# A change to a kernel

A Trainium2 kernel in Tile. Each change is traced through the code before it is run; then its result is given, and at the end why.

## The inputs

From the reference program:

~~~python
kernel_name = 'mk_adaln_d2_jaxref_r4_88abc0'
~~~

The reference program's inputs, by name, type and shape:

~~~text
L0_attn_hidden_states: float32 [16, 512, 256]
L0_attn_Wq: float32 [256, 256]
L0_attn_Wk: float32 [256, 256]
L0_attn_Wv: float32 [256, 256]
L0_attn_Wlr: float32 [32, 256]
L0_attn_Wg: float32 [256, 256]
L0_attn_Wo: float32 [256, 256]
L0_attn_cq: float32 [256, 4]
L0_attn_ck: float32 [256, 4]
L0_attn_cv: float32 [256, 4]
L0_attn_W_in_init: float32 [1, 4, 16, 16]
L0_attn_W_out_init: float32 [1, 4, 16, 16]
L0_attn_ln_g: float32 [16]
L0_attn_ln_b: float32 [16]
L0_ffn_U1: float32 [256, 64]
L0_ffn_V1: float32 [64, 1024]
L0_ffn_b1: float32 [1024]
L0_ffn_U2: float32 [1024, 64]
L0_ffn_V2: float32 [64, 256]
L0_ffn_b2: float32 [256]
L0_c: float32 [16, 256]
L0_wmod: float32 [256, 1536]
L1_attn_w_attn: float32 [768, 256]
L1_attn_w_proj: float32 [256, 256]
L1_ffn_W_r: float32 [256, 256]
L1_ffn_W_k: float32 [256, 256]
L1_ffn_W_v: float32 [256, 256]
L1_ffn_mu_r: float32 [256]
L1_ffn_mu_k: float32 [256]
L1_c: float32 [16, 256]
L1_wmod: float32 [256, 1536]
~~~

## The kernel

This version passes the check below. Parts that the changes do not touch are left out, as marked.

~~~python
import math
from contextlib import ExitStack
import numpy as np
import concourse.bass as bass
import concourse.tile as tile
from concourse import mybir
from concourse._compat import with_exitstack
F32 = mybir.dt.float32
BF16 = mybir.dt.bfloat16
AF = mybir.ActivationFunctionType
ALU = mybir.AluOpType
AX = mybir.AxisListType
PSUM = bass.MemoryType.PSUM
P = 128
B, T, C = 16, 512, 256
H, D, R = 16, 16, 4
CH = 16
TB = 128
NC = TB // CH
HB = 8
G = 4
NH = B // HB
NU = NH * (T // TB)
PT = 32
NPC = TB // PT
CPP = PT // CH
WIN, NGLOB = 64, 4
NKEY = WIN + TB
NS = 4
F, RANK = 1024, 64
EPS = 1e-5
FAR = -(2.0**100)
GELU_C = 0.044715
GELU_K = math.sqrt(2.0 / math.pi)
SIG_FLOOR = 40.0
def fast_weights_constants():
    first = (np.arange(R * D * CH) % CH != 0).astype(np.float32)
    both = np.zeros((P, P + R * D * CH), np.float32)
    both[:, :P] = np.eye(P, dtype=np.float32)
    both[:, P:] = first[None, :]
    return both
def attention_masks():
    q = np.tile(np.arange(WIN), 2)[:, None]
    j = np.arange(TB)[None, :]
    inner = (j > q) & (j <= q + WIN)
    first0 = j <= q
    first1 = inner | (j < NGLOB)
    seen = [inner, first0, first1]
    m = np.concatenate([*seen, *(s.T for s in seen)], 1)
    return np.ascontiguousarray(np.where(m, 0.0, FAR).astype(np.float32))
def parity_scales():
    ch = np.arange(P)
    even = (ch // D) % 2 == 0
    s = 1.0 / math.sqrt(D)
    group, slot = ch // 32, ch % 32
    sel = np.repeat(-(slot[:, None] == np.arange(NS)[None, :]).astype(np.float32)[:, :, None], P, 2)
    k2, pair, _ = np.unravel_index(np.arange(32), (2, 4, NGLOB))
    selg = np.stack(
        [(group[:, None] == pair) & (slot[:, None] == 2 * k2 + blk) for blk in range(2)], 1
    ).astype(np.float32)
    ones_g = np.zeros((P, C), np.float32)
    ones_g[:32] = (np.arange(C) // 32)[None, :] == (4 * k2 + pair)[:, None]
    parts = [
        np.stack([even * s, ~even * s, even, ~even], 1),
        group[:, None] == np.arange(4)[None, :],
        sel.reshape(P, -1),
        -selg.reshape(P, -1),
        ones_g,
        np.ones((P, 32)),
    ]
    return np.ascontiguousarray(np.concatenate([p.astype(np.float32) for p in parts], 1))
@with_exitstack
def adaln_blocks(ctx: ExitStack, tc: tile.TileContext, a: dict, out: bass.AP):
    nc = tc.nc
    mul, add, sub = ALU.mult, ALU.add, ALU.subtract
    const = ctx.enter_context(tc.tile_pool(name="const", bufs=1))
    dram = ctx.enter_context(tc.tile_pool(name="dram", bufs=1, space=bass.MemoryType.DRAM))
    ps_w = ctx.enter_context(tc.tile_pool(name="ps_w", bufs=1, space=PSUM))
    ps = ctx.enter_context(tc.tile_pool(name="ps", bufs=7, space=PSUM))
    nc.scalar.preload_act_table_set("natural_log_exp_and_others")
    def ctile(shape, name):
        return const.tile(shape, F32, tag=name, name=name)
    def bank(name):
        return ps.tile([P, 512], F32, tag="bank", name=name)
    def t2k(name, shape=None):
        return work.tile(shape or [P, 512], F32, tag="t2k", name=name, bufs=6)
    def t4k(name, shape=None):
        return work.tile(shape or [P, 1024], F32, tag="t4k", name=name, bufs=3)
    blocks = ctile([P, P + R * D * CH], "blocks")
    nc.sync.dma_start(blocks, a["blocks"])
    ident, within = blocks[:, :P], blocks[:, P:]
    def weight(name, rows, cols):
        t = ctile([P, rows // P, cols], f"w_{name}")
        nc.sync.dma_start(t, a[name].rearrange("(k p) m -> p k m", p=P))
        return t
    def plain(name, shape):
        t = ctile(shape, f"c_{name}")
        nc.sync.dma_start(t, a[name])
        return t
    w_qkv = [weight(n, C, C) for n in ("WqT", "WkT", "WvT")]
    conv_w = []
    for n in ("cq", "ck", "cv"):
        t = ctile([P, 2, 4], f"w_{n}")
        nc.sync.dma_start(t, a[n].rearrange("(k p) j -> p k j", p=P))
        nc.vector.tensor_scalar(t[:, :, 3:4], t[:, :, 3:4], 1.0, None, add)
        conv_w.append(t)
    w_lr = weight("WlrT", C, 2 * H)
    w_g = weight("WgT", C, C)
    w_o = weight("WoT", C, C)
    ln_g = plain("ln_g", [P, 1])
    ln_b = plain("ln_b", [P, 1])
    w_u1 = weight("U1", C, RANK)
    w_v1 = plain("V1", [RANK, F])
    b1 = plain("b1", [P, F // P])
    w_u2 = weight("U2", F, RANK)
    w_v2 = plain("V2b", [RANK + 1, C])
    w_attn = weight("w_attnT", C, 3 * C)
    w_r = weight("W_rT", C, C)
    w_k = weight("W_kT", C, C)
    w_v = weight("W_vT", C, C)
    mu = plain("mu", [P, 2, 2])
    mu1 = ctile([P, 2, 2], "mu1")
    nc.vector.tensor_scalar(mu1, mu, -1.0, 1.0, mul, add)
    marks = plain("parity", [P, 8 + NS * P + 2 * 32 + C + 32])
    parity, rowgrp = marks[:, :4], marks[:, 4:8]
    sel = marks[:, 8 : 8 + NS * P].rearrange("p (s k) -> p s k", s=NS)
    selg = marks[:, 8 + NS * P : 8 + NS * P + 64].rearrange("p (n k) -> p n k", n=2)
    ones_g = marks[:32, 72 + NS * P : 72 + NS * P + C]
    ones = marks[:, 72 + NS * P + C :]
    masks = const.tile([P, 6, P], BF16, tag="masks", name="masks")
    ident_bf = const.tile([P, P], BF16, tag="ident_bf", name="ident_bf")
    nc.vector.tensor_copy(ident_bf, ident)
    w_proj = ctile([P, 2, 2, C], "w_proj")
    w_init = ctile([P, 2, R * D], "w_init")
    for b in range(HB):
        nc.sync.dma_start(w_init[b * H : (b + 1) * H], a["W_init"].rearrange("n (h x) -> h n x", h=H))
    mhalf = ctile([P, 1], "mhalf")
    nc.vector.memset(mhalf, -0.5)
    def rsqrt(x, n):
        nc.gpsimd.tensor_tensor(x, x, mhalf.to_broadcast([P, n]), ALU.pow)
    def log_sigmoid_tail(src, tmp):
        nc.scalar.activation(tmp, src, AF.Abs)
        nc.scalar.activation(tmp, tmp, AF.Exp, scale=-1.0)
        nc.scalar.activation(tmp, tmp, AF.Ln, bias=1.0)
    def sigmoid(src, tmp):
        log_sigmoid_tail(src, tmp)
        nc.vector.scalar_tensor_tensor(tmp, src, 0.0, tmp, ALU.min, sub)
        nc.scalar.activation(tmp, tmp, AF.Exp)
    gates = dram.tile([4, B, C], F32, tag="gates", name="gates")
    mods = []
    with tc.tile_pool(name="mod", bufs=1) as mp:
        masks_f = mp.tile([P, 6, P], F32, tag="masks_f", name="masks_f")
        nc.sync.dma_start(masks_f, a["masks"].rearrange("p (n k) -> p n k", n=6))
        nc.vector.tensor_copy(masks, masks_f)
        wp = mp.tile([P, 2, C], F32, tag="wp", name="wp")
        nc.sync.dma_start(wp, a["w_projT"].rearrange("(k p) m -> p k m", p=P))
        for par in range(2):
            nc.vector.tensor_scalar(w_proj[:, :, par, :], wp, parity[:, 2 + par : 3 + par], None, mul)
        for layer in range(2):
            cT = mp.tile([P, 2, B], F32, tag="cT", name=f"cT{layer}")
            nc.sync.dma_start(cT, a[f"c{layer}T"].rearrange("(k p) b -> p k b", p=P))
            sig = mp.tile([P, 2, B], F32, tag="sig", name=f"sig{layer}")
            sigmoid(cT, sig)
            nc.vector.tensor_tensor(cT, cT, sig, mul)
            wm = mp.tile([P, 2, 6 * C], F32, tag="wm", name=f"wm{layer}")
            nc.sync.dma_start(wm, a[f"wmod{layer}"].rearrange("(k p) m -> p k m", p=P))
            m = ctile([P, 4, 2, B], f"mod{layer}")
            pm = bank(f"pm{layer}")
            for n, part in enumerate((0, 1, 3, 4)):
                for half in range(2):
                    dst = pm[:, (2 * n + half) * B : (2 * n + half + 1) * B]
                    col = part * C + half * P
                    for k in range(2):
                        nc.tensor.matmul(
# ... lines 175 to 190 left out
            mag = mp.tile([B, 2 * C], F32, tag="mag", name=f"mag{layer}")
            nc.scalar.activation(mag, pg[:B, :], AF.Abs)
            nc.vector.tensor_scalar(mag, mag, 0.25, None, ALU.max)
            sgn = mp.tile([B, 2 * C], F32, tag="sgn", name=f"sgn{layer}")
# ... lines 195 to 210 left out
    def spill(name, shape):
        spilled[name] = dram.tile(shape, F32, tag=name, name=name)
        return spilled[name]
    stage = ctx.enter_context(tc.tile_pool(name="stage", bufs=2))
    work = ctx.enter_context(tc.tile_pool(name="work", bufs=2))
    rec = ctx.enter_context(tc.tile_pool(name="rec", bufs=2))
    def hidden(name, cols=TB):
        t = work.tile([P, 2 * G * (TB + 1)], F32, tag="hT", name=name, bufs=2)
        return t[:, : 2 * G * cols].rearrange("p (k b t) -> p k b t", k=2, b=G)
    def norm_T(x, g, layer, which, b0, tag, hT):
        m = mods[layer]
        mv = work.tile([P, G, 2], F32, tag="mv", name=f"mv_{tag}")
        for b in range(G):
            st = work.tile([P, 6], F32, tag="st", name=f"st_{tag}_{b}", bufs=4)
            nc.vector.bn_stats(st, x[:, b, :])
            nc.vector.bn_aggr(mv[:, b, :], st)
        rs = work.tile([P, G], F32, tag="rs", name=f"rs_{tag}")
        nc.gpsimd.tensor_scalar(rs, mv[:, :, 1], EPS, None, add)
        rsqrt(rs, G)
        for b2 in range(G // 2):
            pt = bank(f"pt_{tag}_{b2}")
            for n in range(2):
                b = 2 * b2 + n
                xn = work.tile([P, C], F32, tag="xn", name=f"xn_{tag}_{b}", bufs=2)
# ... lines 235 to 247 left out
    def load_gate(n, b, tag):
        gt = work.tile([P, 2, C], F32, tag="gate", name=f"gate_{tag}", bufs=2)
        src = gates[n, b : b + 2, :]
        nc.sync.dma_start(gt, src.partition_broadcast(P))
        return gt.rearrange("p b c -> p (b c)")
    def gated_residual(x, b2, po, gt, tag):
        up = t2k(f"up_{tag}")
        nc.vector.tensor_tensor(up, po, gt, mul)
        xs = x[:, 2 * b2 : 2 * b2 + 2, :].rearrange("p b c -> p (b c)")
        nc.gpsimd.tensor_tensor(xs, xs, up, add)
    def place(u):
        return u % NH, u // NH
    def load_x(u, g, name):
        half, tb = place(u)
        b0 = half * HB + g * G
        x = stage.tile([P, G, C], F32, tag="x", name=name, bufs=3)
        nc.sync.dma_start(x, a["x"][b0 : b0 + G, tb * TB : (tb + 1) * TB, :].rearrange("b t c -> t b c"))
        return x
    def prepare(u):
        half, tb = place(u)
# ... lines 268 to 272 left out
        for g in range(2):
# ... lines 274 to 288 left out
            for n in range(3):
                for k2 in range(2):
# ... lines 291 to 302 left out
                    xp = work.tile([P, G, TB + 3], F32, tag="xp", name=f"xp{tag}", bufs=2)
                    if tb == 0:
                        nc.gpsimd.memset(xp[:, :, 0:3], 0.0)
                    else:
                        nc.gpsimd.tensor_copy(xp[:, :, 0:3], tg)
                    nc.scalar.copy(xp[:, :, 3:], ppb)
                    if tb < T // TB - 1:
                        nc.gpsimd.tensor_copy(tg, xp[:, :, TB:])
                    y = t2k(f"y{tag}", [P, G, TB])
                    nc.scalar.activation(y, ppb, AF.Copy, scale=conv_w[n][:, k2, 3:4])
                    for j in range(3):
                        nc.vector.scalar_tensor_tensor(
                            y, xp[:, :, j : j + TB], conv_w[n][:, k2, j : j + 1], y, mul, add
                        )
                    s = t2k(f"s{tag}", [P, G, TB])
                    sigmoid(y, s)
                    nc.gpsimd.tensor_tensor(s, s, y, mul)
                    for pc in range(NPC):
                        nc.sync.dma_start(
                            spilled[f"{'qkv'[n]}{u}_{pc}"][gs, k2 * H // 2 : (k2 + 1) * H // 2].rearrange(
                                "b h d t -> (h d) b t"
                            ),
                            s[:, :, pc * PT : (pc + 1) * PT],
                        )
            gT = spill(f"gT{u}_{g}", [P, 2, G * TB])
# ... lines 328 to 336 left out
    XW = R * D
    fw = ps_w.tile([P, 512], F32, tag="fw", name="fw")
    def fast(half):
        t = fw[:, 4 * half * XW : 4 * (half + 1) * XW]
        part = lambda n, m: t[:, n * XW : (n + m) * XW].rearrange("p (r d) -> p r d", d=D)
        return dict(w_in=part(0, 1), w_in1=part(1, 1), w_out=part(2, 1), w_outs=part(2, 2))
    fws = [fast(half) for half in range(NH)]
    for f in fws:
        for n, name in enumerate(("w_in", "w_out")):
            nc.vector.tensor_copy(f[name], w_init[:, n, :].rearrange("p (r d) -> p r d", d=D))
    def small(name, n):
        return rec.tile([P, n], F32, tag=f"s{n}", name=name, bufs=5)
    def big(name):
        return rec.tile([P, R * D * CH], F32, tag="prod", name=name, bufs=6)
    def scores(engine, tok, w, dst, tag):
        pr = big(f"sc_{tag}").rearrange("p (r t d) -> p r t d", r=R, t=CH)
        every = [P, R, CH, D]
        engine.tensor_tensor(pr, tok.unsqueeze(1).to_broadcast(every), w.unsqueeze(2).to_broadcast(every), mul)
        nc.vector.tensor_reduce(dst, pr, AX.X, add)
    def outer(engine, hid, tok, tag):
        pr = big(f"pd_{tag}").rearrange("p (r d t) -> p r d t", r=R, d=D)
        every = [P, R, D, CH]
        engine.tensor_tensor(pr, hid.unsqueeze(2).to_broadcast(every), tok.unsqueeze(1).to_broadcast(every), mul)
        return pr
    def softmax_tokens(s, n, rate, tag):
        mx = small(f"mx_{tag}", n)
        nc.vector.tensor_reduce(mx, s, AX.X, ALU.max)
        e = small(f"e_{tag}", n * CH).rearrange("p (r t) -> p r t", t=CH)
        nc.vector.tensor_tensor(e, s, mx.unsqueeze(2).to_broadcast([P, n, CH]), sub)
        nc.scalar.activation(e, e, AF.Exp, scale=1.0 / math.sqrt(D))
        sm = small(f"sm_{tag}", n)
        nc.vector.tensor_reduce(sm, e, AX.X, add)
        nc.vector.reciprocal(sm, sm)
        nc.vector.scalar_tensor_tensor(e, e, rate, sm.unsqueeze(2).to_broadcast([P, n, CH]), mul, mul)
        return e
    def inverse_root(x):
        nc.scalar.activation(x, x, AF.Ln)
        nc.scalar.activation(x, x, AF.Exp, scale=-0.5)
    def over_d(t):
        return t.unsqueeze(1).to_broadcast([P, D, PT])
    def sum_d(t, x, tag):
        nc.vector.tensor_reduce(t, x.rearrange("p d t -> p t d"), AX.X, add)
    def load_piece(u, pc):
        tag = f"{u}_{pc}"
        s = {}
        for n in "kvq":
            s[n] = rec.tile([P, D, PT], F32, tag=f"dt_{n}", name=f"dt_{n}{tag}", bufs=4)
            nc.sync.dma_start(s[n], spilled[f"{n}{u}_{pc}"].rearrange("b h d t -> (b h) d t"))
        lr = rec.tile([P, 2, PT], F32, tag="lr", name=f"lr{tag}", bufs=3)
        nc.sync.dma_start(lr, spilled[f"lr{u}_{pc}"].rearrange("b h j t -> (b h) j t"))
        nc.scalar.activation(lr, lr, AF.Copy, bias=0.001)
        tmp = small(f"lrt{tag}", 2 * PT).rearrange("p (j t) -> p j t", j=2)
        log_sigmoid_tail(lr, tmp)
        nc.vector.scalar_tensor_tensor(lr, lr, 0.0, tmp, ALU.max, add)
        s["lr"] = lr
        for n in "kq":
            sq = big(f"sq_{n}{tag}")[:, : D * PT].rearrange("p (d t) -> p d t", d=D)
            nc.scalar.activation(sq, s[n], AF.Square)
            ss = small(f"ss_{n}{tag}", PT)
            sum_d(ss, sq, tag)
            inverse_root(ss)
            nc.gpsimd.tensor_tensor(s[n], s[n], over_d(ss), mul)
        return s
    def recur(u, pc, c, s):
        f = fws[place(u)[0]]
        tag = f"{u}_{pc}_{c}"
        cs = slice(c * CH, (c + 1) * CH)
        k_dt, v_dt, q_dt, lr = s["k"][:, :, cs], s["v"][:, :, cs], s["q"][:, :, cs], s["lr"]
        lr_in, lr_out = lr[:, 0, c * CH : c * CH + 1], lr[:, 1, c * CH : c * CH + 1]
        tok = rec.tile([P, 3, CH, D], F32, tag="tok", name=f"tok{tag}", bufs=3)
        for n, x in enumerate((k_dt, q_dt, v_dt)):
            nc.scalar.copy(tok[:, n], x.rearrange("p d t -> p t d"))
        k, q, v = (tok[:, n] for n in range(3))
        w_in, w_in1, w_out, w_outs = f["w_in"], f["w_in1"], f["w_out"], f["w_outs"]
        sc = small(f"scs{tag}", 2 * XW).rearrange("p (r t) -> p r t", r=R)
        scores(nc.vector, k, w_in, sc[:, :, :CH], f"k{tag}")
        scores(nc.vector, q, w_in, sc[:, :, CH:], f"q{tag}")
        p_out = softmax_tokens(sc[:, :, :CH], R, lr_out, f"k{tag}")
        d_out = outer(nc.gpsimd, p_out, v_dt, f"o1{tag}")
        mx = small(f"mr{tag}", 2 * CH)
        nc.vector.tensor_reduce(mx, sc.rearrange("p r t -> p t r"), AX.X, ALU.max)
        hid = small(f"hid{tag}", R * 2 * CH).rearrange("p (r t) -> p r t", r=R)
        every = [P, R, 2 * CH]
        nc.vector.tensor_tensor(hid, sc, mx.unsqueeze(1).to_broadcast(every), sub)
        nc.scalar.activation(hid, hid, AF.Exp)
        sm = small(f"smr{tag}", 2 * CH)
        nc.vector.tensor_reduce(sm, hid.rearrange("p r t -> p t r"), AX.X, add)
        nc.vector.reciprocal(sm, sm)
        nc.vector.tensor_tensor(sm[:, :CH], sm[:, :CH], lr[:, 1, cs], mul)
        nc.vector.tensor_tensor(hid, hid, sm.unsqueeze(1).to_broadcast(every), mul)
        kh, qh = hid[:, :, :CH], hid[:, :, CH:]
        kv = outer(nc.gpsimd, kh, v_dt, f"kv{tag}")
        nc.vector.tensor_tensor(kv[:, :, :, 0], kv[:, :, :, 0], w_out, add)
        upto = big(f"upto{tag}")
        nc.vector.tensor_tensor_scan(upto, within, kv.rearrange("p r d t -> p (r d t)"), 0.0, mul, add)
        upto = upto.rearrange("p (r d t) -> p r d t", r=R, d=D)
        nc.vector.tensor_copy(w_outs[:, :R], upto[:, :, :, CH - 1])
        def total(pr, name):
            t = small(f"{name}{tag}", XW).rearrange("p (r d) -> p r d", r=R)
            nc.vector.tensor_reduce(t, pr, AX.X, add)
            return t
        sv = small(f"sv{tag}", 2 * XW).rearrange("p (r t) -> p r t", t=CH)
        nc.vector.tensor_tensor(w_outs[:, R:], total(d_out, "do1"), w_outs[:, :R], add)
        for n in range(2):
            scores(nc.vector, v, w_outs[:, n * R : (n + 1) * R], sv[:, n * R : (n + 1) * R], f"v{n}{tag}")
        p_in = softmax_tokens(sv, 2 * R, lr_in, f"v{tag}")
        d_in = [outer(nc.gpsimd, p_in[:, n * R : (n + 1) * R], k_dt, f"i{n}{tag}") for n in range(2)]
        nc.vector.tensor_tensor(w_in1, total(d_in[0], "di0"), w_in, add)
        nc.vector.tensor_tensor(w_in, total(d_in[1], "di1"), w_in1, add)
        sk = small(f"sk{tag}", XW).rearrange("p (r t) -> p r t", t=CH)
        scores(nc.vector, k, w_in1, sk, f"k2{tag}")
        p_out = softmax_tokens(sk, R, lr_out, f"k2{tag}")
        d_out = outer(nc.gpsimd, p_out, v_dt, f"o2{tag}")
        nc.vector.tensor_tensor(w_out, total(d_out, "do2"), w_outs[:, R:], add)
        po = outer_out(qh, upto, tag)
        nc.gpsimd.tensor_tensor(po[:, :2], po[:, :2], po[:, 2:], add)
        nc.gpsimd.tensor_tensor(q_dt, po[:, 0], po[:, 1], add)
    def outer_out(qh, upto, tag):
        po = big(f"po{tag}").rearrange("p (r d t) -> p r d t", r=R, d=D)
        nc.gpsimd.tensor_tensor(po, qh.unsqueeze(2).to_broadcast([P, R, D, CH]), upto, mul)
        return po
    def finish_piece(u, pc, s):
        tag = f"{u}_{pc}"
        o = s["q"]
        mean = small(f"om{tag}", PT)
        sum_d(mean, o, tag)
        nc.vector.tensor_scalar(mean, mean, 1.0 / D, None, mul)
        nc.gpsimd.tensor_tensor(o, o, over_d(mean), sub)
        sq = big(f"osq{tag}")[:, : D * PT].rearrange("p (d t) -> p d t", d=D)
        nc.scalar.activation(sq, o, AF.Square)
        var = small(f"ov{tag}", PT)
        sum_d(var, sq, tag)
        nc.vector.tensor_scalar(var, var, 1.0 / D, EPS, mul, add)
        inverse_root(var)
        nc.gpsimd.tensor_tensor(o, o, over_d(var), mul)
        nc.sync.dma_start(spilled[f"o{tag}"].rearrange("b h d t -> (b h) d t"), o)
    def finish_fast_weights(u, g, x):
        half, tb = place(u)
        b0 = half * HB
        gs = slice(g * G, (g + 1) * G)
        gT = t4k(f"gT{u}_{g}", [P, 2, G * TB])
        nc.sync.dma_start(gT, spilled[f"gT{u}_{g}"])
        oT = t4k(f"oT{u}_{g}", [P, 2, G, TB])
        for pc in range(NPC):
            for k2 in range(2):
                nc.sync.dma_start(
                    oT[:, k2, :, pc * PT : (pc + 1) * PT],
                    spilled[f"o{u}_{pc}"][gs, k2 * H // 2 : (k2 + 1) * H // 2].rearrange("b h d t -> (h d) b t"),
                )
        of = oT.rearrange("p k b t -> p (k b t)")
        nc.scalar.activation(of, of, AF.Identity, scale=ln_g, bias=ln_b)
        nc.gpsimd.tensor_tensor(of, of, gT.rearrange("p k t -> p (k t)"), mul)
        for b2 in range(2):
            gt = load_gate(0, b0 + g * G + 2 * b2, f"a{u}_{g}_{b2}")
            po = bank(f"pwo{u}_{g}_{b2}")
            for n in range(2):
                for k in range(2):
                    nc.tensor.matmul(
                        po[:, n * C : (n + 1) * C],
                        lhsT=oT[:, k, 2 * b2 + n, :],
                        rhs=w_o[:, k, :],
                        start=k == 0,
                        stop=k == 1,
                    )
            gated_residual(x, b2, po, gt, f"a{u}_{g}_{b2}")
    def low_rank_ffn(i, g, x):
        b0 = place(i)[0] * HB
        hT = hidden(f"hTb{i}_{g}")
        norm_T(x, g, 0, 1, b0, f"b{i}_{g}", hT)
        pp = bank(f"pP{i}_{g}")
        for k in range(2):
            nc.tensor.matmul(
                pp[:RANK, :], lhsT=w_u1[:, k, :], rhs=hT[:, k].rearrange("p b t -> p (b t)"), start=k == 0, stop=k == 1
            )
        pT = t2k(f"PT{i}_{g}")[:RANK]
        nc.scalar.copy(pT, pp[:RANK, :])
        pq = bank(f"pQ{i}_{g}")
        for f in range(F // P):
            tag = f"{i}_{g}_{f}"
            ph = bank(f"ph{tag}")
            nc.tensor.matmul(ph, lhsT=w_v1[:, f * P : (f + 1) * P], rhs=pT, start=True, stop=True)
            xg = t2k(f"xg{tag}")
            nc.scalar.activation(xg, ph, AF.Identity, bias=b1[:, f : f + 1])
            z = t2k(f"z{tag}")
            nc.scalar.activation(z, ph, AF.Square, bias=b1[:, f : f + 1])
            nc.vector.scalar_tensor_tensor(z, z, 1.0 / GELU_C, xg, add, mul)
            scale = -2.0 * GELU_K * GELU_C
            nc.gpsimd.tensor_scalar(z, z, 3e38, SIG_FLOOR / scale, ALU.min, ALU.max)
            nc.scalar.activation(z, z, AF.Exp, scale=scale)
            nc.scalar.activation(z, z, AF.Ln, bias=1.0)
            nc.scalar.activation(z, z, AF.Exp, scale=-1.0)
            nc.gpsimd.tensor_tensor(z, z, xg, mul)
            nc.tensor.matmul(pq[:RANK, :], lhsT=w_u2[:, f, :], rhs=z, start=f == 0, stop=f == F // P - 1)
        qT = q_bias
        nc.scalar.copy(qT[:RANK, :], pq[:RANK, :])
        for b2 in range(2):
            gt = load_gate(1, b0 + g * G + 2 * b2, f"b{i}_{g}_{b2}")
            po = bank(f"pv2{i}_{g}_{b2}")
            for n in range(2):
                b = 2 * b2 + n
                nc.tensor.matmul(
                    po[:, n * C : (n + 1) * C], lhsT=qT[:, b * TB : (b + 1) * TB], rhs=w_v2, start=True, stop=True
                )
            gated_residual(x, b2, po, gt, f"b{i}_{g}_{b2}")
    def window_attention(i, g, x):
        half, tb = place(i)
# ... lines 543 to 548 left out
        keys = stage.tile([P, 2, G, NKEY], F32, tag="keys", name=f"keys{i}_{g}", bufs=1)
        values = stage.tile([P, G, C], F32, tag="values", name=f"values{i}_{g}", bufs=1)
        if inner:
            mixed = stage.tile([P, G, C], F32, tag="mixed", name=f"mixed{i}_{g}", bufs=1)
            vglob = stage.tile([P, G, C], F32, tag="vglob", name=f"vglob{i}_{g}", bufs=1)[:32]
# ... lines 554 to 556 left out
        qs = stage.tile([P, 2, G, 2, 2, WIN], F32, tag="qs", name=f"qs{i}_{g}", bufs=1)
        for k2 in range(2):
# ... lines 559 to 609 left out
        def window(b, k2, blk):
            lo = WIN * blk if inner else WIN
            return keys[:, k2, b, lo : lo + TB]
        def add_mask(dst, query_first):
            m = masks[:, 0 if query_first else 3]
            if inner:
                m = m.unsqueeze(1).to_broadcast([P, NS, P])
            else:
                m = masks[:, 1:3] if query_first else masks[:, 4:6]
                m = m.unsqueeze(1).to_broadcast([P, 2, 2, P])
            nc.tensor.matmul(dst, lhsT=ident_bf, rhs=m, start=False, stop=True, skip_group_check=True)
        def mm(dst, lhsT, rhs, start=False):
            nc.tensor.matmul(dst, lhsT=lhsT, rhs=rhs, start=start, stop=False, skip_group_check=True)
        slots = [(s, s // 2, s % 2) for s in range(NS)]
        for b2 in range(G // 2):
            gt = load_gate(2, b0 + g * G + 2 * b2, f"c{i}_{g}_{b2}")
            po = bank(f"pproj{i}_{g}_{b2}")
            for n in range(2):
                b = 2 * b2 + n
                bb = b0 + g * G + b
                tag = f"{i}_{g}_{b}"
                q = lambda k2, blk: qs[:, k2, b, blk].rearrange("p e t -> p (e t)")
                sc = [bank(f"sc{tag}_{j}") for j in range(4)]
                for s, k2, blk in slots:
                    for j in range(4):
                        rows = slice(32 * j, 32 * (j + 1))
                        mm(sc[j][:, s * P : (s + 1) * P], q(k2, blk)[rows], window(b, k2, blk)[rows], s == 0)
                mx = maxima[b % 2]
                for j in range(4):
                    add_mask(sc[j], True)
                    nc.vector.tensor_reduce(
                        mx[:, 32 * j : 32 * j + NS], sc[j].rearrange("p (s k) -> p s k", s=NS), AX.X, ALU.max
                    )
                if inner:
                    sg = bank(f"sg{tag}")
                    for s, k2, blk in slots:
                        mm(sg[:, 16 * s : 16 * (s + 1)], q(k2, blk), kglob[:, k2, bb, 16 * k2 : 16 * (k2 + 1)], s == 0)
                    mg = work.tile([P, 16], F32, tag="mg", name=f"mg{tag}", bufs=2)
                    nc.vector.tensor_reduce(
                        mg, sg[:, :64].rearrange("p (x g) -> p x g", g=NGLOB), AX.X, ALU.max
                    )
                    mv = mx.rearrange("p (j x) -> p j x", j=4)[:, :, :NS]
                    nc.vector.tensor_tensor(mv, mv, mg.rearrange("p (s j) -> p j s", s=NS), ALU.max)
                pt = bank(f"pmx{tag}")
                nc.tensor.transpose(pt[:, :P], mx, ident)
                mxT = work.tile([P, P], F32, tag="mxT", name=f"mxT{tag}", bufs=2)
                nc.scalar.copy(mxT, pt[:, :P])
                st = [bank(f"st{tag}_{j}") for j in range(4)]
                for s, k2, blk in slots:
                    for j in range(4):
                        rows = slice(32 * j, 32 * (j + 1))
                        mm(st[j][:, s * P : (s + 1) * P], window(b, k2, blk)[rows], q(k2, blk)[rows], s == 0)
                for s, k2, blk in slots:
                    for j in range(4):
                        rows = slice(32 * j, 32 * (j + 1))
                        mm(st[j][:, s * P : (s + 1) * P], sel[rows, s], mxT[rows])
                pT = []
                for j in range(4):
                    add_mask(st[j], False)
                    pT.append(t2k(f"pT{tag}_{j}"))
                    nc.scalar.activation(pT[j], st[j], AF.Exp)
                py, pz = bank(f"py{tag}"), bank(f"pz{tag}")
                if inner:
                    tg = bank(f"tg{tag}")
                    for k2 in range(2):
                        mm(tg[:32, : 2 * P], kglob[:, k2, bb], qs[:, k2, b].rearrange("p n e t -> p (n e t)"), k2 == 0)
                    for blk in range(2):
                        mm(tg[:32, blk * P : (blk + 1) * P], selg[:, blk], mxT)
                    pg = work.tile([32, 2 * P], F32, tag="pg", name=f"pg{tag}", bufs=2)
                    nc.scalar.activation(pg, tg[:32, : 2 * P], AF.Exp)
                    for dst, v in ((py, vglob[:, b]), (pz, ones_g)):
                        for k2 in range(2):
                            for j in range(4):
                                cols = slice(k2 * P + 32 * j, k2 * P + 32 * (j + 1))
                                mm(dst[32 * j : 32 * (j + 1), k2 * 2 * P : (k2 + 1) * 2 * P], v[:, cols], pg, k2 == 0)
                for s, k2, blk in slots:
                    v = mixed if inner and blk == 0 else values
                    for j in range(4):
                        cols = slice(k2 * P + 32 * j, k2 * P + 32 * (j + 1))
                        mm(
                            py[32 * j : 32 * (j + 1), s * P : (s + 1) * P],
                            v[:, b, cols],
                            pT[j][:, s * P : (s + 1) * P],
                            s == 0 and not inner,
                        )
                for s, k2, blk in slots:
                    for j in range(4):
                        mm(
                            pz[32 * j : 32 * (j + 1), s * P : (s + 1) * P],
                            ones,
                            pT[j][:, s * P : (s + 1) * P],
                            s == 0 and not inner,
                        )
                rs = t2k(f"rs{tag}")
# ... lines 704 to 707 left out
                for k2 in range(2):
                    nc.vector.tensor_tensor(
                        yT[:, k2].rearrange("p e n t -> p n e t"), halves(py)[:, k2], halves(rs)[:, k2], mul
                    )
                for k2 in range(2):
# ... lines 713 to 721 left out
    def channel_mix(i, g, x):
        half, tb = place(i)
# ... lines 724 to 744 left out
        for k2 in range(2):
# ... lines 746 to 755 left out
            nc.scalar.activation(kf, pk, AF.Relu)
            nc.gpsimd.tensor_tensor(kf, kf, kf, mul)
        for b2 in range(2):
            gt = load_gate(3, b0 + g * G + 2 * b2, f"d{i}_{g}_{b2}")
            pr = bank(f"pr{i}_{g}_{b2}")
            for n in range(2):
                for k in range(2):
                    nc.tensor.matmul(
                        pr[:, n * C : (n + 1) * C],
                        lhsT=xr[:, k, 2 * b2 + n, :],
                        rhs=w_r[:, k, :],
# ... lines 767 to 769 left out
            sg = t2k(f"sg{i}_{g}_{b2}")
            sigmoid(pr, sg)
            nc.gpsimd.tensor_tensor(sg, sg, gt, mul)
            pv = bank(f"pkv{i}_{g}_{b2}")
            for n in range(2):
                for k in range(2):
# ... lines 776 to 781 left out
                    )
            nc.vector.tensor_tensor(sg, pv, sg, mul)
            xs = x[:, 2 * b2 : 2 * b2 + 2, :].rearrange("p b c -> p (b c)")
            nc.gpsimd.tensor_tensor(xs, xs, sg, add)
        nc.sync.dma_start(
            out[b0 + g * G : b0 + (g + 1) * G, tb * TB : (tb + 1) * TB, :].rearrange("b t c -> t b c"), x
        )
    def rest(u):
        for g in range(2):
            x = load_x(u, g, f"x{u}_{g}")
            finish_fast_weights(u, g, x)
            low_rank_ffn(u, g, x)
            window_attention(u, g, x)
            channel_mix(u, g, x)
    prepare(0)
    for u in range(NU + 1):
        for m in range(NPC // 2):
            now = [(u - n, n * NPC // 2 + m) for n in range(2) if 0 <= u - n < NU]
            pieces = [load_piece(*n) for n in now]
            for c in range(CPP):
                for n, s in zip(now, pieces):
                    recur(*n, c, s)
            for n, s in zip(now, pieces):
                finish_piece(*n, s)
        if u > 1:
            rest(u - 2)
        if u + 1 < NU:
            prepare(u + 1)
    rest(NU - 1)
def kernel(**inputs):
    import concourse.bacc as _bacc
    from concourse.bass_utils import run_bass_kernel_spmd as _run
    I = {k: np.asarray(v) for k, v in inputs.items()}
    cont = np.ascontiguousarray
    arrays = {
        "x": cont(I["L0_attn_hidden_states"]),
        "blocks": fast_weights_constants(),
        "masks": attention_masks(),
        "parity": parity_scales(),
        "WqT": cont(I["L0_attn_Wq"].T),
        "WkT": cont(I["L0_attn_Wk"].T),
# ... lines 823 to 829 left out
        "W_init": cont(
            np.stack([I[f"L0_attn_W_{n}_init"][0].transpose(1, 0, 2).reshape(-1) for n in ("in", "out")])
        ),
        "ln_g": cont(np.tile(I["L0_attn_ln_g"], P // D)[:, None]),
        "ln_b": cont(np.tile(I["L0_attn_ln_b"], P // D)[:, None]),
        "U1": cont(I["L0_ffn_U1"]),
        "V1": cont(I["L0_ffn_V1"]),
        "b1": cont(I["L0_ffn_b1"].reshape(F // P, P).T),
        "U2": cont(I["L0_ffn_U2"]),
        "V2b": cont(np.concatenate([I["L0_ffn_V2"], I["L0_ffn_b2"][None, :]], 0)),
        "c0T": cont(I["L0_c"].T),
        "wmod0": cont(I["L0_wmod"]),
# ... lines 842 to 845 left out
        "W_vT": cont(I["L1_ffn_W_v"].T),
        "mu": cont(np.stack([I["L1_ffn_mu_r"], I["L1_ffn_mu_k"]]).reshape(2, 2, P).transpose(2, 0, 1)),
        "c1T": cont(I["L1_c"].T),
        "wmod1": cont(I["L1_wmod"]),
    }
    nc = _bacc.Bacc("TRN2", target_bir_lowering=False, num_devices=1)
    aps = {
        n: nc.dram_tensor(f"in_{n}_dram", v.shape, mybir.dt.from_np(v.dtype), kind="ExternalInput").ap()
        for n, v in arrays.items()
    }
    out = nc.dram_tensor("out_dram", (B, T, C), F32, kind="ExternalOutput").ap()
# ... lines 857 to 861 left out
~~~

## The check

Each version is built for the chip and then run in the instruction-level simulator with its race detector on. The run must end, and the outputs must be finite and agree with the reference within bounds. A version can fail by a data race, a semaphore race, a deadlock, NaN or inf, wrong values, a read of memory that it has not written, or a refusal by the build. The simulator fills memory that was never written with NaN and refuses most reads of bytes that still belong to an earlier tile. Tile gives a tile its slot at its first write; tiles of one tag take their slots in the order in which the code first writes them, while other ready work may be reordered; a deadlock over slots is found when the kernel is built. The race detector takes semaphore waits and drains, with what follows from them, as order. Queue order serves between TensorE's matmuls and transposes, except in the row-tile case below; on another engine it does not order a compute instruction's write after an earlier compute instruction's read, whatever the distance. It also counts as data races, when nothing orders them, two engines on one PSUM bank and 32-partition quadrant, reads included; two matmuls from different row tiles of one tiling mode into one bank and quadrant; and two Pool instructions in which different Q7 cores both read or both write the same 16 partitions, the cores being counted from each operand's start partition. A wait on an engine's compute instruction covers its earlier compute instructions. Most reads of SBUF or PSUM bytes last written under another tensor's name are refused, padding included.

## Change 1, to the kernel above

~~~diff
--- before.py
+++ after.py
@@ -53,7 +53,7 @@
     even = (ch // D) % 2 == 0
     s = 1.0 / math.sqrt(D)
     group, slot = ch // 32, ch % 32
-    sel = np.repeat(-(slot[:, None] == np.arange(NS)[None, :]).astype(np.float32)[:, :, None], P, 2)
+    sel = -(slot[:, None] == np.arange(NS)[None, :]).astype(np.float32)
     k2, pair, _ = np.unravel_index(np.arange(32), (2, 4, NGLOB))
     selg = np.stack(
         [(group[:, None] == pair) & (slot[:, None] == 2 * k2 + blk) for blk in range(2)], 1
@@ -63,10 +63,9 @@
     parts = [
         np.stack([even * s, ~even * s, even, ~even], 1),
         group[:, None] == np.arange(4)[None, :],
-        sel.reshape(P, -1),
+        sel,
         -selg.reshape(P, -1),
         ones_g,
-        np.ones((P, 32)),
     ]
     return np.ascontiguousarray(np.concatenate([p.astype(np.float32) for p in parts], 1))
 @with_exitstack
@@ -121,12 +120,12 @@
     mu = plain("mu", [P, 2, 2])
     mu1 = ctile([P, 2, 2], "mu1")
     nc.vector.tensor_scalar(mu1, mu, -1.0, 1.0, mul, add)
-    marks = plain("parity", [P, 8 + NS * P + 2 * 32 + C + 32])
-    parity, rowgrp = marks[:, :4], marks[:, 4:8]
-    sel = marks[:, 8 : 8 + NS * P].rearrange("p (s k) -> p s k", s=NS)
-    selg = marks[:, 8 + NS * P : 8 + NS * P + 64].rearrange("p (n k) -> p n k", n=2)
-    ones_g = marks[:32, 72 + NS * P : 72 + NS * P + C]
-    ones = marks[:, 72 + NS * P + C :]
+    marks = plain("parity", [P, 8 + NS + 2 * 32 + C])
+    parity, rowgrp, sel = marks[:, :4], marks[:, 4:8], marks[:, 8 : 8 + NS]
+    selg = marks[:, 8 + NS : 72 + NS].rearrange("p (n k) -> p n k", n=2)
+    ones_g = marks[:32, 72 + NS :]
+    ones = ctile([P, 32], "ones")
+    nc.vector.memset(ones, 1.0)
     masks = const.tile([P, 6, P], BF16, tag="masks", name="masks")
     ident_bf = const.tile([P, P], BF16, tag="ident_bf", name="ident_bf")
     nc.vector.tensor_copy(ident_bf, ident)
@@ -344,27 +343,29 @@
     for f in fws:
         for n, name in enumerate(("w_in", "w_out")):
             nc.vector.tensor_copy(f[name], w_init[:, n, :].rearrange("p (r d) -> p r d", d=D))
-    def small(name, n):
-        return rec.tile([P, n], F32, tag=f"s{n}", name=name, bufs=5)
-    def big(name):
-        return rec.tile([P, R * D * CH], F32, tag="prod", name=name, bufs=6)
-    def scores(engine, tok, w, dst, tag):
-        pr = big(f"sc_{tag}").rearrange("p (r t d) -> p r t d", r=R, t=CH)
+    def small(half, name, n):
+        return rec.tile([P, n], F32, tag=f"s{n}_{half}", name=name, bufs={XW: 5, 2 * XW: 3}.get(n, 4))
+    def big(half, name):
+        return rec.tile([P, R * D * CH], F32, tag=f"prod_{half}", name=name, bufs=4)
+    def scores(half, engine, tok, w, dst, tag):
+        pr = big(half, f"sc_{tag}").rearrange("p (r t d) -> p r t d", r=R, t=CH)
         every = [P, R, CH, D]
         engine.tensor_tensor(pr, tok.unsqueeze(1).to_broadcast(every), w.unsqueeze(2).to_broadcast(every), mul)
         nc.vector.tensor_reduce(dst, pr, AX.X, add)
-    def outer(engine, hid, tok, tag):
-        pr = big(f"pd_{tag}").rearrange("p (r d t) -> p r d t", r=R, d=D)
+    def outer(half, engine, hid, tok, tag):
+        pr = big(half, f"pd_{tag}").rearrange("p (r d t) -> p r d t", r=R, d=D)
         every = [P, R, D, CH]
         engine.tensor_tensor(pr, hid.unsqueeze(2).to_broadcast(every), tok.unsqueeze(1).to_broadcast(every), mul)
         return pr
-    def softmax_tokens(s, n, rate, tag):
-        mx = small(f"mx_{tag}", n)
+    def exp_tokens(half, s, n, tag):
+        mx = small(half, f"mx_{tag}", n)
         nc.vector.tensor_reduce(mx, s, AX.X, ALU.max)
-        e = small(f"e_{tag}", n * CH).rearrange("p (r t) -> p r t", t=CH)
+        e = small(half, f"e_{tag}", n * CH).rearrange("p (r t) -> p r t", t=CH)
         nc.vector.tensor_tensor(e, s, mx.unsqueeze(2).to_broadcast([P, n, CH]), sub)
         nc.scalar.activation(e, e, AF.Exp, scale=1.0 / math.sqrt(D))
-        sm = small(f"sm_{tag}", n)
+        return e
+    def over_tokens(half, e, n, rate, tag):
+        sm = small(half, f"sm_{tag}", n)
         nc.vector.tensor_reduce(sm, e, AX.X, add)
         nc.vector.reciprocal(sm, sm)
         nc.vector.scalar_tensor_tensor(e, e, rate, sm.unsqueeze(2).to_broadcast([P, n, CH]), mul, mul)
@@ -377,6 +378,7 @@
     def sum_d(t, x, tag):
         nc.vector.tensor_reduce(t, x.rearrange("p d t -> p t d"), AX.X, add)
     def load_piece(u, pc):
+        half = place(u)[0]
         tag = f"{u}_{pc}"
         s = {}
         for n in "kvq":
@@ -385,20 +387,21 @@
         lr = rec.tile([P, 2, PT], F32, tag="lr", name=f"lr{tag}", bufs=3)
         nc.sync.dma_start(lr, spilled[f"lr{u}_{pc}"].rearrange("b h j t -> (b h) j t"))
         nc.scalar.activation(lr, lr, AF.Copy, bias=0.001)
-        tmp = small(f"lrt{tag}", 2 * PT).rearrange("p (j t) -> p j t", j=2)
+        tmp = small(half, f"lrt{tag}", 2 * PT).rearrange("p (j t) -> p j t", j=2)
         log_sigmoid_tail(lr, tmp)
         nc.vector.scalar_tensor_tensor(lr, lr, 0.0, tmp, ALU.max, add)
         s["lr"] = lr
         for n in "kq":
-            sq = big(f"sq_{n}{tag}")[:, : D * PT].rearrange("p (d t) -> p d t", d=D)
+            sq = big(half, f"sq_{n}{tag}")[:, : D * PT].rearrange("p (d t) -> p d t", d=D)
             nc.scalar.activation(sq, s[n], AF.Square)
-            ss = small(f"ss_{n}{tag}", PT)
+            ss = small(half, f"ss_{n}{tag}", PT)
             sum_d(ss, sq, tag)
             inverse_root(ss)
             nc.gpsimd.tensor_tensor(s[n], s[n], over_d(ss), mul)
         return s
     def recur(u, pc, c, s):
-        f = fws[place(u)[0]]
+        half = place(u)[0]
+        f = fws[half]
         tag = f"{u}_{pc}_{c}"
         cs = slice(c * CH, (c + 1) * CH)
         k_dt, v_dt, q_dt, lr = s["k"][:, :, cs], s["v"][:, :, cs], s["q"][:, :, cs], s["lr"]
@@ -408,63 +411,68 @@
             nc.scalar.copy(tok[:, n], x.rearrange("p d t -> p t d"))
         k, q, v = (tok[:, n] for n in range(3))
         w_in, w_in1, w_out, w_outs = f["w_in"], f["w_in1"], f["w_out"], f["w_outs"]
-        sc = small(f"scs{tag}", 2 * XW).rearrange("p (r t) -> p r t", r=R)
-        scores(nc.vector, k, w_in, sc[:, :, :CH], f"k{tag}")
-        scores(nc.vector, q, w_in, sc[:, :, CH:], f"q{tag}")
-        p_out = softmax_tokens(sc[:, :, :CH], R, lr_out, f"k{tag}")
-        d_out = outer(nc.gpsimd, p_out, v_dt, f"o1{tag}")
-        mx = small(f"mr{tag}", 2 * CH)
+        sc = small(half, f"scs{tag}", 2 * XW).rearrange("p (r t) -> p r t", r=R)
+        scores(half, nc.vector, k, w_in, sc[:, :, :CH], f"k{tag}")
+        scores(half, nc.vector, q, w_in, sc[:, :, CH:], f"q{tag}")
+        p_out = exp_tokens(half, sc[:, :, :CH], R, f"k{tag}")
+        mx = small(half, f"mr{tag}", 2 * CH)
         nc.vector.tensor_reduce(mx, sc.rearrange("p r t -> p t r"), AX.X, ALU.max)
-        hid = small(f"hid{tag}", R * 2 * CH).rearrange("p (r t) -> p r t", r=R)
+        hid = small(half, f"hid{tag}", R * 2 * CH).rearrange("p (r t) -> p r t", r=R)
         every = [P, R, 2 * CH]
         nc.vector.tensor_tensor(hid, sc, mx.unsqueeze(1).to_broadcast(every), sub)
         nc.scalar.activation(hid, hid, AF.Exp)
-        sm = small(f"smr{tag}", 2 * CH)
+        yield
+        d_out = outer(half, nc.gpsimd, over_tokens(half, p_out, R, lr_out, f"k{tag}"), v_dt, f"o1{tag}")
+        sm = small(half, f"smr{tag}", 2 * CH)
         nc.vector.tensor_reduce(sm, hid.rearrange("p r t -> p t r"), AX.X, add)
         nc.vector.reciprocal(sm, sm)
         nc.vector.tensor_tensor(sm[:, :CH], sm[:, :CH], lr[:, 1, cs], mul)
         nc.vector.tensor_tensor(hid, hid, sm.unsqueeze(1).to_broadcast(every), mul)
         kh, qh = hid[:, :, :CH], hid[:, :, CH:]
-        kv = outer(nc.gpsimd, kh, v_dt, f"kv{tag}")
+        kv = outer(half, nc.gpsimd, kh, v_dt, f"kv{tag}")
+        yield
         nc.vector.tensor_tensor(kv[:, :, :, 0], kv[:, :, :, 0], w_out, add)
-        upto = big(f"upto{tag}")
-        nc.vector.tensor_tensor_scan(upto, within, kv.rearrange("p r d t -> p (r d t)"), 0.0, mul, add)
-        upto = upto.rearrange("p (r d t) -> p r d t", r=R, d=D)
+        upto = kv
+        flat = kv.rearrange("p r d t -> p (r d t)")
+        nc.vector.tensor_tensor_scan(flat, within, flat, 0.0, mul, add)
         nc.vector.tensor_copy(w_outs[:, :R], upto[:, :, :, CH - 1])
         def total(pr, name):
-            t = small(f"{name}{tag}", XW).rearrange("p (r d) -> p r d", r=R)
+            t = small(half, f"{name}{tag}", XW).rearrange("p (r d) -> p r d", r=R)
             nc.vector.tensor_reduce(t, pr, AX.X, add)
             return t
-        sv = small(f"sv{tag}", 2 * XW).rearrange("p (r t) -> p r t", t=CH)
+        sv = small(half, f"sv{tag}", 2 * XW).rearrange("p (r t) -> p r t", t=CH)
         nc.vector.tensor_tensor(w_outs[:, R:], total(d_out, "do1"), w_outs[:, :R], add)
         for n in range(2):
-            scores(nc.vector, v, w_outs[:, n * R : (n + 1) * R], sv[:, n * R : (n + 1) * R], f"v{n}{tag}")
-        p_in = softmax_tokens(sv, 2 * R, lr_in, f"v{tag}")
-        d_in = [outer(nc.gpsimd, p_in[:, n * R : (n + 1) * R], k_dt, f"i{n}{tag}") for n in range(2)]
+            scores(half, nc.vector, v, w_outs[:, n * R : (n + 1) * R], sv[:, n * R : (n + 1) * R], f"v{n}{tag}")
+        p_in = exp_tokens(half, sv, 2 * R, f"v{tag}")
+        yield
+        p_in = over_tokens(half, p_in, 2 * R, lr_in, f"v{tag}")
+        d_in = [outer(half, nc.gpsimd, p_in[:, n * R : (n + 1) * R], k_dt, f"i{n}{tag}") for n in range(2)]
+        yield
         nc.vector.tensor_tensor(w_in1, total(d_in[0], "di0"), w_in, add)
         nc.vector.tensor_tensor(w_in, total(d_in[1], "di1"), w_in1, add)
-        sk = small(f"sk{tag}", XW).rearrange("p (r t) -> p r t", t=CH)
-        scores(nc.vector, k, w_in1, sk, f"k2{tag}")
-        p_out = softmax_tokens(sk, R, lr_out, f"k2{tag}")
-        d_out = outer(nc.gpsimd, p_out, v_dt, f"o2{tag}")
+        sk = small(half, f"sk{tag}", XW).rearrange("p (r t) -> p r t", t=CH)
+        scores(half, nc.vector, k, w_in1, sk, f"k2{tag}")
+        p_out = exp_tokens(half, sk, R, f"k2{tag}")
+        yield
+        d_out = outer(half, nc.gpsimd, over_tokens(half, p_out, R, lr_out, f"k2{tag}"), v_dt, f"o2{tag}")
+        yield
         nc.vector.tensor_tensor(w_out, total(d_out, "do2"), w_outs[:, R:], add)
-        po = outer_out(qh, upto, tag)
+        po = upto
+        nc.gpsimd.tensor_tensor(po, qh.unsqueeze(2).to_broadcast([P, R, D, CH]), upto, mul)
         nc.gpsimd.tensor_tensor(po[:, :2], po[:, :2], po[:, 2:], add)
         nc.gpsimd.tensor_tensor(q_dt, po[:, 0], po[:, 1], add)
-    def outer_out(qh, upto, tag):
-        po = big(f"po{tag}").rearrange("p (r d t) -> p r d t", r=R, d=D)
-        nc.gpsimd.tensor_tensor(po, qh.unsqueeze(2).to_broadcast([P, R, D, CH]), upto, mul)
-        return po
     def finish_piece(u, pc, s):
+        half = place(u)[0]
         tag = f"{u}_{pc}"
         o = s["q"]
-        mean = small(f"om{tag}", PT)
+        mean = small(half, f"om{tag}", PT)
         sum_d(mean, o, tag)
         nc.vector.tensor_scalar(mean, mean, 1.0 / D, None, mul)
         nc.gpsimd.tensor_tensor(o, o, over_d(mean), sub)
-        sq = big(f"osq{tag}")[:, : D * PT].rearrange("p (d t) -> p d t", d=D)
+        sq = big(half, f"osq{tag}")[:, : D * PT].rearrange("p (d t) -> p d t", d=D)
         nc.scalar.activation(sq, o, AF.Square)
-        var = small(f"ov{tag}", PT)
+        var = small(half, f"ov{tag}", PT)
         sum_d(var, sq, tag)
         nc.vector.tensor_scalar(var, var, 1.0 / D, EPS, mul, add)
         inverse_root(var)
@@ -662,7 +670,7 @@
                 for s, k2, blk in slots:
                     for j in range(4):
                         rows = slice(32 * j, 32 * (j + 1))
-                        mm(st[j][:, s * P : (s + 1) * P], sel[rows, s], mxT[rows])
+                        mm(st[j][:, s * P : (s + 1) * P], sel[rows, s : s + 1].to_broadcast([32, P]), mxT[rows])
                 pT = []
                 for j in range(4):
                     add_mask(st[j], False)
@@ -793,16 +801,35 @@
             low_rank_ffn(u, g, x)
             window_attention(u, g, x)
             channel_mix(u, g, x)
+    def chain(half):
+        for u in range(half, NU, NH):
+            piece = load_piece(u, 0)
+            for m in range(NPC):
+                ahead = None
+                for c in range(CPP):
+                    yield from recur(u, m, c, piece)
+                    if c == 0 and m + 1 < NPC:
+                        ahead = load_piece(u, m + 1)
+                    yield "chunk"
+                finish_piece(u, m, piece)
+                piece = ahead
+    def advance(it):
+        for step in it:
+            if step == "chunk":
+                return
+            yield
     prepare(0)
+    chains = [chain(half) for half in range(NH)]
     for u in range(NU + 1):
-        for m in range(NPC // 2):
-            now = [(u - n, n * NPC // 2 + m) for n in range(2) if 0 <= u - n < NU]
-            pieces = [load_piece(*n) for n in now]
-            for c in range(CPP):
-                for n, s in zip(now, pieces):
-                    recur(*n, c, s)
-            for n, s in zip(now, pieces):
-                finish_piece(*n, s)
+        live = [chains[v % NH] for v in (u, u - 1) if 0 <= v < NU]
+        for _ in range(NC // 2):
+            turns = [advance(it) for it in live]
+            if len(turns) > 1:
+                for _ in range(3):
+                    next(turns[0], None)
+            done = False
+            while not done:
+                done = all([next(t, True) for t in turns])
         if u > 1:
             rest(u - 2)
         if u + 1 < NU:
~~~

### Trace

1. Hunks, in order.
- `parity_scales`: `sel` shrinks from [P, NS·P] to [P, NS]; the ones block leaves the host array.
- Constants: `marks` width becomes `8 + NS + 2 * 32 + C`; `ones` is a new `ctile` set by a VectorE memset.
- `small`/`big`: tags split per half; `prod_{half}` has bufs=4; `s{n}_{half}` has 5 (n=64), 3 (n=128), else 4; the softmax is split in two.
- `load_piece`, `finish_piece`: take `half`.
- `recur`: a generator; the scan and `po` run in place on `kv`.
- `window_attention`: lhsT becomes a step-0 broadcast of one `sel` column.
- Main loop: two chains, staggered, with the next piece loaded ahead. The tags `dt_*` (4), `lr` (3) and `tok` (3) stay shared.

2. `marks` layout. Host columns: 4 + 4 + 4 + 64 + 256 = 332; tile: 8+4+64+256 = 332. `selg` is 12:76 and `ones_g` is 76:332. These match. `ones` is written under its own name before the `pz` matmuls.

3. SBUF, bytes per partition, with small tiles counted at their raw size.
- `prod`: 4096 each; 6 → 2×4 slots, +8192.
- Small sizes in use: n=4 (`mx`, `sm`), 8, 32, 64, 128, i.e. 16, 32, 128, 256, 512 bytes. Before: 5×944 = 4720. After, per half: 64+128+512+1280+1536 = 3520, so 7040 for both, +2320.
- `marks`: 872 → 332 columns, −2160; `ones` +128.
- Net: about +8480. The total cannot be formed, since lines that allocate constant tiles are left out. The shrinking of `sel` shows space is tight, so a refusal stays possible.

4. Does `prod_{half}` fit in 4 slots? One `recur`, in order: sc_k, sc_q (each released after its reduce), d_out, kv, sc_v0, sc_v1, d_in0, d_in1, sc_k2, d_out2. `kv` lives to the end. `total(d_out, "do1")` is written before the v scores. The peak is kv, d_in0, d_in1 plus one more, which is 4. No read of d_in depends on sc_k2. `sq` and `osq` are short-lived. No cycle.

5. `s128_{half}` with 3 slots: `scs`, `hid`, `sv`, `e_v` (2R·CH = 128). `scs` is last read by `nc.vector.tensor_tensor(hid, sc, ...)` before the first yield. `hid` lives to the `po` multiply. `e_v` is written from `sv` while `hid` lives: hid, sv, e_v = 3, with `scs` already released. The next chunk's `scs` takes the slot of `sv`, whose readers come earlier. It fits exactly.

6. `s64_{half}` with 5 slots: e_k, do1, di0, di1, sk, e_k2, do2, lrt. At most `sk` and `e_k2` need each other. `s32` with 4: mr, smr, ss, om, ov, all short. `s4`, `s8`: `mx` is dead before `sm`. These close.

7. Loop counts. NH=2, NU=8, NPC=4, CPP=2, NC//2=4. Each unit has 8 chunks. Chain 0 is live at u=0..7, giving 32 advances for 4 units × 8 chunks. Chain 1 is live at u=1..8, also 32. At u=0 chain 0 does unit 0 chunks 0–3; at u=1 chunks 4–7, while chain 1 does unit 1 chunks 0–3; at u=2 chain 0 starts unit 2. `advance` leaves through `return` inside `for step in it`; `chains` keeps the generator alive, so it resumes. `next(t, True)` gives None until exhaustion, and the list form steps both. In the body order, `prepare(u + 1)` precedes `load_piece(u+1, 0)`, which is traced at iteration u+1.

8. When is the last `finish_piece` of a unit traced? The chain code is `yield "chunk"` inside the c loop, with `finish_piece(u, m, piece)` after it. `advance` returns at "chunk", so `finish_piece(u, m)` is traced only on the next advance. Unit 0: advance 8, the last of u=1, stops at the "chunk" of (m=3, c=1). `finish_piece(0, 3)` comes at the first advance of u=2 (live = chains[0], chains[1]), and `rest(0)` follows at the end of u=2. The order holds. Middle case, unit 3: chunks at u=3,4; finish at the start of u=5, where v=5 makes chain 1 live; `rest(3)` at the end of u=5. It holds.

9. The last trips. Unit 6 (chain 0): chunks at u=6,7; the 32nd advance stops at the "chunk" of (6, 3, 1). At u=8, `live = [chains[v % NH] for v in (u, u - 1) if 0 <= v < NU]` keeps only v=7, chain 1. Chain 0 is never resumed, so `finish_piece(6, 3)` is never traced. Chain 1's 32nd advance at u=8 stops at (7, 3, 1), and no line drains it before `rest(NU - 1)`. `finish_piece(7, 3)` is also lost. The old loop called `finish_piece(*n, s)` for every piece.

10. Following it. `finish_piece` holds the only printed write of `spilled[f"o{tag}"]`: `nc.sync.dma_start(spilled[f"o{tag}"].rearrange(...), o)`. `rest(6)` at u=8 runs `finish_fast_weights(6, 0, x)`, which loops `for pc in range(NPC)` and DMAs from `spilled[f"o{u}_{pc}"]`. With pc=3 it reads DRAM tile `o6_3`, which has no writer. The creation of these tiles is in left-out lines of `prepare`; no printed line fills them. The same happens for `o7_3`. This read occurs on every schedule. If it were let through, NaN would fill tokens 96–127 of `oT` and pass through `w_o` into `x`.

11. Could an earlier fault intervene? Shared tags: each chain holds its piece and `ahead`, so `dt_*` peaks at 4 of 4. `lr` has 3 slots against up to 4 pieces. Both chains are at c==0 on the same advance. Chain A loads `ahead` at the end of advance 1 (3 live); chain B then loads its own (4th), needing a release. A's current `lr` is last read in its chunk c=1, traced later. That chunk's `tok` copies sit on ScalarE after B's `nc.scalar.activation(lr, lr, ...)` in trace order, but Tile may move other ready work ahead. The tag order rule matters: B's `sq`, `ss`, `lrt` use B's own tags, and A's chunk 1 uses `_A` tags and `tok`. A's chunk 1 needs nothing from B's load that waits for the `lr` slot, so it can run, release `lr` and free B. `tok` order is A1 then B1; B1's `e_k` waits behind `lrt` in `s64_B`, and A2's `tok` still finds a third slot. No certain cycle, though the margin is thin.

12. In-place scan: `tensor_tensor_scan(flat, within, flat, ...)` has identical in and out patterns, both inputs from partition 0; each element is read before it is written. `po = upto` is overwritten after the `w_outs[:, :R]` copy, which Tile orders. The step-0 lhsT holds the same values as the old repeated `sel`; the Trainium skill does not say whether a zero-step stationary operand is legal, so a build refusal remains open.

13. Weighing. The missing `finish_piece(6, 3)` and `finish_piece(7, 3)` are certain, and `rest(6)` reads unwritten DRAM. Space (step 3), the broadcast lhsT (step 12) and the `lr` slots (step 11) would be met earlier, at build, but are only possible. The forecast is a read of never-written memory at `o6_3`, with NaN or a build refusal of the writerless tile as the alternative form.

Verdict before the run: it reads memory that it has not written, or goes out of bounds (chance of passing: 3 in 100).

### Result

The version produced NaN or inf.

~~~text
NonfiniteError: o6_3_15397 has 16384 nan elements, 100%
~~~

## Trying a fix

Step 9 found it: `finish_piece(6, 3)` stands behind the last "chunk" and is never traced. `o6_3` therefore has no writer, and 16384 is one [4, 8, 16, 32] read of it by `rest(6)`. `o7_3` shares the fault; finishing before the yield mends both.

~~~diff
--- before.py
+++ after.py
@@ -811,6 +811,7 @@
                     if c == 0 and m + 1 < NPC:
                         ahead = load_piece(u, m + 1)
+                    if c == CPP - 1:
+                        finish_piece(u, m, piece)
                     yield "chunk"
-                finish_piece(u, m, piece)
                 piece = ahead
     def advance(it):
~~~

Each chain's 32nd advance now traces its last `finish_piece` before stopping, so `o6_3` and `o7_3` are written before `rest(6)` and `rest(7)`. Within each half the order of first writes per tag is unchanged, no tile is added, and `dt_q` can be released earlier. The build and the earlier units already got through. What remains is a race or value error hidden by the NaN, or a scheduling change from the moved lines. Chance of passing: 89 in 100.

The patched version passed the check.

The run confirms that `o6_3` and `o7_3` are now written before they are read; the patched version was not run on a chip. The patch cures the fault and gives up no part of the change. "no tile is added" is false: the two calls regained add `om`, `osq` and `ov` tiles in existing tags; no tag or slot is added. No other printed place needs mending.

## Why change 1 failed

The lines after any `yield` of a generator are traced only if the generator is resumed there. Before the change, the main loop called `finish_piece(*n, s)` directly for every piece, with no yield in front. The fault would spoil outputs on a chip too (not run): the code itself never produces these values, so tokens 480–511 of all 16 batches would be computed from leftover DRAM contents.

The trace in hindsight. Steps 8 to 10 decided it and hold. The verdict named the failure as a read of unwritten memory; the check reported it as NaN, which step 13 gave only as an alternative form.

Step 10 rested on left-out `prepare` lines for the creation of the `o` tiles; the message shows that nothing there fills `o6_3`, that the build accepted the writerless tile, and that the read surfaced as NaN. Step 3 could not form the total. The runs settle space, the `lr` slots of step 11 and the broadcast lhsT of step 12 for the build; the patched version's pass also bears out that operand's values in the simulator. On a chip it is not run. The second loss, `o7_3`, was not reported separately, and the patched version shows no sign of it.

To carry over. When a loop body becomes a generator driven by a counted number of advances, run the last advance of each chain by hand and check that every write placed after the last `yield` at which it stops is still traced before its reader.
